# Ordering of the shared row scratch in the vector engine's layer-0 epilogue of a hand-synchronised four-layer GNN kernel

A Trainium2 kernel in raw Bass, reviewed for correctness before it was run.

## The reference

~~~python
import numpy as np
import jax
import jax.numpy as jnp
def _softmax(x, axis=-1):
    return jax.nn.softmax(x, axis=axis)
def _gelu(x):
    return jax.nn.gelu(x, approximate=True)
def _silu(x):
    return jax.nn.silu(x)
def _sigmoid(x):
    return jax.nn.sigmoid(x)
def _layernorm(x, axis=-1, eps=1e-5):
    m = jnp.mean(x, axis=axis, keepdims=True)
    v = jnp.var(x, axis=axis, keepdims=True)
    return (x - m) / jnp.sqrt(v + eps)
def _scatter_add(tgt, idx, src, axis=0):
    return tgt.at[idx].add(src)
def _segment_sum(src, seg, n):
    return jax.ops.segment_sum(src, seg, n)
kernel_name = 'mk_adj_preln_d4_adj_64_9318b7'
def setup_inputs(seed: int = 0):
    np.random.seed(seed)
    _w = jnp.asarray
    def _rec_inputs():
        import jax
        import jax.numpy as jnp
        _gk = jax.random.key(seed)
        x = 0.5001 + 0.2887 * jax.random.normal(jax.random.fold_in(_gk, 1), (4096, 64), jnp.float32)
        _w = (1.0 + jnp.arange(4096, dtype=jnp.float32)) ** -0.5
        _w = _w / _w.mean()
        _pij = jnp.clip(0.00390625 * _w[:, None] * _w[None, :], 0.0, 1.0)
        _a = jax.random.uniform(jax.random.fold_in(_gk, 2), (4096, 4096)) < _pij
        _a = jnp.logical_or(_a, jnp.eye(4096, dtype=bool))
        _af = _a.astype(jnp.float32)
        _af = _af * jax.random.uniform(jax.random.fold_in(_gk, 3), (4096, 4096), jnp.float32, 0.05, 1)
        adj = _af
        return x, adj
    x, adj = _rec_inputs()
    def _L0_gnn_setup():
        import jax, jax.numpy as jnp
        import numpy as np
        N = 10000
        DIM = 64
        F_CONST = 1.0
        B_CONST = 0.1
        R_CONST = 0.01
        key = jax.random.key(seed)
        k1, k2 = jax.random.split(key)
        t = jnp.zeros((1,), dtype=jnp.float32)
        x = jax.random.uniform(k1, (N, DIM), dtype=jnp.float32)
        A = jax.random.uniform(k2, (N, N), dtype=jnp.float32)
        return {'t': t, 'x': x, 'A': A}
    _L0_gnn_all = _L0_gnn_setup()
    _L0_gnn_in = {k: v for k, v in _L0_gnn_all.items() if k in ('t', )}
    del _L0_gnn_all
    def _L1_gnn_setup():
        import jax, jax.numpy as jnp
        import numpy as np
        HOP = 2
        N = 16384
        HIDDEN = 64
        key = jax.random.key(seed)
        k1, k2, k3 = jax.random.split(key, 3)
        user_embs = jax.random.normal(k1, (N, HIDDEN), dtype=jnp.float32)
        adj = jax.random.uniform(k2, (N, N), dtype=jnp.float32)
        limit = float(np.sqrt(6.0 / (2 * HIDDEN + HIDDEN)))
        W = jax.random.uniform(k3, (HOP, 2 * HIDDEN, HIDDEN), dtype=jnp.float32, minval=-limit, maxval=limit)
        return {'user_embs': user_embs, 'adj': adj, 'W': W}
    _L1_gnn_all = _L1_gnn_setup()
    _L1_gnn_in = {k: v for k, v in _L1_gnn_all.items() if k in ('W', )}
    del _L1_gnn_all
    def _L2_gnn_setup():
        import jax, jax.numpy as jnp
        import numpy as np
        N, D_IN, D_OUT = (8192, 64, 64)
        MAX_NEIGH = 100
        DECAY = 0.5
        key = jax.random.key(seed)
        k1, k2, k3, k4 = jax.random.split(key, 4)
        stdv = 1.0 / np.sqrt(D_OUT)
        inputs = {'input': jax.random.normal(k1, (N, D_IN), dtype=jnp.float32), 'adj': jax.random.randint(k2, (N, N), 0, 2).astype(jnp.float32), 'weight': jax.random.uniform(k3, (D_IN, D_OUT), minval=-stdv, maxval=stdv, dtype=jnp.float32), 'bias': jax.random.uniform(k4, (D_OUT,), minval=-stdv, maxval=stdv, dtype=jnp.float32)}
        return inputs
    _L2_gnn_all = _L2_gnn_setup()
    _L2_gnn_in = {k: v for k, v in _L2_gnn_all.items() if k in ('weight', 'bias', )}
    del _L2_gnn_all
    def _L3_gnn_setup():
        import jax, jax.numpy as jnp
        import numpy as np
        N, D, H = (16384, 64, 256)
        GAIN = 0.2
        key = jax.random.key(seed)
        ks = jax.random.split(key, 6)
        X = jax.random.normal(ks[0], (N, D), dtype=jnp.float32)
        t = jax.random.uniform(ks[1], (1,), dtype=jnp.float32)
        Wt = jax.random.uniform(ks[2], (N, N), dtype=jnp.float32)
        B = GAIN * jnp.eye(D, dtype=jnp.float32) + 0.01 * jax.random.normal(ks[3], (D, D), dtype=jnp.float32)
        W1 = jax.random.normal(ks[4], (D + 1, H), dtype=jnp.float32) * (1.0 / np.sqrt(D + 1))
        b1 = jnp.zeros((H,), dtype=jnp.float32)
        W2 = jax.random.normal(ks[5], (H, D), dtype=jnp.float32) * (1.0 / np.sqrt(H))
        b2 = jnp.zeros((D,), dtype=jnp.float32)
        return {'X': X, 't': t, 'Wt': Wt, 'B': B, 'W1': W1, 'b1': b1, 'W2': W2, 'b2': b2}
    _L3_gnn_all = _L3_gnn_setup()
    _L3_gnn_in = {k: v for k, v in _L3_gnn_all.items() if k in ('t', 'B', 'W1', 'b1', 'W2', 'b2', )}
    del _L3_gnn_all
    return {
        "x": x,
        "adj": adj,
        "L0_gnn_t": _L0_gnn_in["t"],
        "L1_gnn_W": _L1_gnn_in["W"],
        "L2_gnn_weight": _L2_gnn_in["weight"],
        "L2_gnn_bias": _L2_gnn_in["bias"],
        "L3_gnn_t": _L3_gnn_in["t"],
        "L3_gnn_B": _L3_gnn_in["B"],
        "L3_gnn_W1": _L3_gnn_in["W1"],
        "L3_gnn_b1": _L3_gnn_in["b1"],
        "L3_gnn_W2": _L3_gnn_in["W2"],
        "L3_gnn_b2": _L3_gnn_in["b2"],
    }
def reference(x, adj, L0_gnn_t, L1_gnn_W, L2_gnn_weight, L2_gnn_bias, L3_gnn_t, L3_gnn_B, L3_gnn_W1, L3_gnn_b1, L3_gnn_W2, L3_gnn_b2):
    import jax
    import jax.numpy as jnp
    def _L0_gnn_ref(t, x, A):
        import jax, jax.numpy as jnp
        import numpy as np
        N = 10000
        DIM = 64
        F_CONST = 1.0
        B_CONST = 0.1
        R_CONST = 0.01
        Ax = A @ x
        outer = R_CONST * jnp.sum(x * Ax, axis=1, keepdims=True)
        return F_CONST - B_CONST * x - outer
    def _L1_gnn_ref(user_embs, adj, W):
        import jax, jax.numpy as jnp
        import numpy as np
        HOP = 2
        N = 16384
        HIDDEN = 64
        x = user_embs
        for k in range(HOP):
            agg = adj @ x
            x = jnp.tanh(jnp.concatenate([agg, x], axis=1) @ W[k])
        return x
    def _L2_gnn_ref(input, adj, weight, bias):
        import jax, jax.numpy as jnp
        import numpy as np
        N, D_IN, D_OUT = (8192, 64, 64)
        MAX_NEIGH = 100
        DECAY = 0.5
        support = input @ weight
        mask = (adj != 0).astype(support.dtype)
        rank = jnp.cumsum(mask, axis=1)
        deg = rank[:, -1:]
        k = jnp.minimum(deg, float(MAX_NEIGH))
        pos = rank - (deg - k)
        w = mask * jnp.where(pos > 0, DECAY ** (k - pos), 0.0)
        out = w @ support + bias
        return out
    def _L3_gnn_ref(X, t, Wt, B, W1, b1, W2, b2):
        import jax, jax.numpy as jnp
        import numpy as np
        N, D, H = (16384, 64, 256)
        GAIN = 0.2
        n = X.shape[0]
        tcol = jnp.broadcast_to(t.reshape(1, 1), (n, 1))
        h = jnp.tanh(jnp.concatenate([X, tcol], axis=1) @ W1 + b1)
        u_intra = h @ W2 + b2
        XB = X @ B.T
        u_comm = Wt @ XB - jnp.sum(Wt, axis=1, keepdims=True) * XB
        return u_intra + u_comm
    h = jnp.maximum(_layernorm(x, axis=-1), 0.0)
    x = x + _L0_gnn_ref(L0_gnn_t, h, adj)
    h = jnp.maximum(_layernorm(x, axis=-1), 0.0)
    x = x + _L1_gnn_ref(h, adj, L1_gnn_W)
    h = jnp.maximum(_layernorm(x, axis=-1), 0.0)
    x = x + _L2_gnn_ref(h, adj, L2_gnn_weight, L2_gnn_bias)
    h = jnp.maximum(_layernorm(x, axis=-1), 0.0)
    x = x + _L3_gnn_ref(h, L3_gnn_t, adj, L3_gnn_B, L3_gnn_W1, L3_gnn_b1, L3_gnn_W2, L3_gnn_b2)
    return x
_drawn_inputs = setup_inputs
def setup_inputs(seed=0):
    import zlib
    import numpy as np
    out = dict(_drawn_inputs(seed))
    spreads = {'L3_gnn_b1': (0.0, 0.1), 'L3_gnn_b2': (0.0, 0.1)}
    factors = {}
    for name, (base, spread) in spreads.items():
        noise = np.random.default_rng([zlib.crc32(name.encode()), seed]).standard_normal(out[name].shape)
        drawn = base * np.exp(spread * noise) if base else spread * noise
        out[name] = jnp.asarray(drawn.astype(out[name].dtype))
    for name, factor in factors.items():
        out[name] = (out[name] * factor).astype(out[name].dtype)
    return out
~~~

## The kernel before

This version failed with a data race:

~~~text
RaceCondition: Single-core race (core 0)
WRITE(tS) without proper synchronization with prior op READ(tS) which is DVE instruction #226, but this WRITE is only synchronized with DVE instructions through #225.
Prior Instruction I-2963 : DVE TensorScalarPtr wait:S[rows_scaled]>=7 out=[dt.float32@X1_set+1536:[[2048, 128], [1, 256]]] in=[dt.float32@tS_set:[[256, 128], [1, 256]], 0, 8] op0=AluOpType.max reverse0=False op1=AluOpType.mult reverse1=False apply_transpose=False is_tensor_scalar_addr=False is_scalar_tensor_tensor=False is_tensor_tensor_scan=False negate_second_output=False  update:S[h_ready]++1
Current Instruction I-2965 : DVE TensorTensor wait:S[nat_evac]>=8 out=[dt.float32@tS_set:[[256, 128], [1, 256]]] in=[dt.float32@X0_set+1792:[[2048, 128], [1, 256]], dt.float32@natS_set:[[260, 128], [1, 256]]] op=AluOpType.mult  update:S[link]++1
~~~

~~~python
from contextlib import ExitStack
import numpy as np
import concourse.bass as bass
from concourse import mybir
ALU = mybir.AluOpType
ACT = mybir.ActivationFunctionType
AX_X = mybir.AxisListType.X
F32 = mybir.dt.float32
F16 = mybir.dt.float16
BF16 = mybir.dt.bfloat16
U16 = mybir.dt.uint16
P = 128
N = 4096
D = 64
NT = N // P
W = 512
NC = N // W
TQ = 2
NQ = NT // TQ
BLK = TQ * W
CH = 4 * D
EPS = 1e-5
PRO_GROUPS = 4
SCRATCH = 1024
L0, L1A, L1B, L2, L3 = range(5)
SWEEPS = (L0, L1A, L1B, L3)
def cached_qs(c):
    if c == 0:
        return (0, 1, 2, 3, 4)
    return (0, 3, 6, 9, 12) if c % 2 == 0 else (0, 4, 8, 12)
CACHE_SLOT = {}
for _c in range(NC):
    for _q in cached_qs(_c):
        CACHE_SLOT[_c, _q] = len(CACHE_SLOT)
NSLOTS = len(CACHE_SLOT)
MOST_CACHED = max(len(cached_qs(_c)) for _c in range(NC))
def cached_before(c, i):
    return sum(len(cached_qs(k)) > i for k in range(c))
def order(p):
    return range(NQ - 1, -1, -1) if p == L2 else range(NQ)
LAND = 6
LOADS = [(p, c, q) for p in range(5) for c in range(NC) for q in order(p) if (c, q) not in CACHE_SLOT]
LOAD_NO = {what: i for i, what in enumerate(LOADS)}
SCALE = 4096.0
NEIGH = 100
BIT = 128.0
L2_UNSCALE = 2.0 ** (127 - NEIGH) / SCALE
COLS = {}
_at = 0
for _name, _n in (("wagg0", D), ("wx0", D), ("wagg1", D), ("wx1", D), ("l2w", D), ("bT", D), ("w1", 256),
                  ("w2", 2 * D), ("w1t", 2), ("b1", 2), ("t", 1), ("bias", D), ("b2", D),
                  ("ident", P), ("join", D), ("ones", 1)):
    COLS[_name] = (_at, _at + _n)
    _at += _n
NCOLS = _at
def sweep_no(p, c, i=NQ - 1):
    return NQ * (NC * SWEEPS.index(p) + c) + i
def nat_no(p, c, i=0):
    return {L0: c, L1A: 8 + c, L1B: 16 + 2 * c + i, L2: 32 + 2 * c + i, L3: 48 + c}[p]
def copied_no(p, c, i=0):
    return {L0: c, L1B: 8 + 2 * c + i, L2: 24 + c, L3: 32 + c}[p]
def tr_no(p, c, i=0):
    return {L1A: c, L1B: 8 + 2 * c + i, L2: 24 + c, L3: 32 + c}[p]
def row_no(p, c):
    return {L0: c, L1B: 8 + c, L2: 16 + c, L3: 24 + c}[p]
def norm_no(p, c):
    return PRO_GROUPS + row_no(p, c)
HELD = 2
WRING = 4
def weigh_order(c):
    pairs = list(range(NQ))
    return pairs[HELD:14] + pairs[:HELD] + pairs[14:] if c == 0 else pairs
def weigh_no(c, pair):
    return NQ * c + weigh_order(c).index(pair)
def weight_slot(c, pair):
    if c == 0 and pair < HELD:
        return WRING + pair
    return (NQ * c + pair - HELD) % WRING
def weight_before(c, pair):
    g = NQ * c + pair - WRING
    return (g // NQ, g % NQ) if g >= HELD else None
LATE = (8,)
HT_PE = {L1B: 5, L2: 6}
HT_ACT = {L1B: 6, L2: 7}
ROW_STAGES = {"rows": 0, "centre": 2, "variance": 3, "norm": 5, "transpose": 5, "transposed": 9, "hidden": 9,
              "tanh0": 13, "tanh1": 14, "intra": 15}
ROW_STAGES_00 = {"rows": 9, "centre": 12, "variance": 14}
ROW_STAGES_0 = {"norm": 0, "transpose": 0, "transposed": 4, "hidden": 4, "tanh0": 7, "tanh1": 8, "intra": 9}
ROW_STAGES_1 = {"rows": 2, "centre": 5, "variance": 6, "norm": 8, "transpose": 8, "transposed": 11, "hidden": 11,
                "tanh0": 14, "tanh1": 15, "intra": 15}
STAGES_L1B = {0: 1, 1: 3, 3: 7, 4: 8, 5: 10, 6: 14, 7: 15}
QUICK = {L1A: {0: 0, 1: 1, 3: 4, 4: 5, 5: 6, 6: 7, 7: 9}, L1B: {0: 0, 1: 1, 3: 4},
         L2: {3: 2, 4: 3, 5: 5, 6: 7, 7: 8, 8: 8},
         L3: {0: 1, 1: 1, 2: 3, 4: 3, 5: 5, 6: 6, 7: 10, 8: 12}}
SUM_STAGES = {"sums": 3, "summed": 7, "result": 11, "store": 13}
SUM_STAGES_0 = {"sums": 10, "summed": 11, "result": 12, "store": 13}
def stages_after(p, c, b, before, before2):
    def at_block(stages, e):
        return [(k, e) for k, at in stages.items() if at == b]
    if p != L0 and c == 0:
        found = at_block(QUICK[p], before)
        return found + at_block(ROW_STAGES_00, (p, c)) if p == L3 else found
    if p == L3:
        if c == 1:
            return at_block(ROW_STAGES_0, before) + at_block(SUM_STAGES_0, before) + at_block(ROW_STAGES_1, (p, c))
        return at_block(SUM_STAGES, before) + at_block(ROW_STAGES, (p, c))
    if p == L1B:
        return at_block({8: 2}, before2) if before2 and b == 2 else at_block(STAGES_L1B, before)
    found = []
    if b % 2 and before:
        if before2 and p == L2 and 8 + b // 2 in LATE:
            found.append((8 + b // 2, before2))
        found.append((b // 2, before))
    return found
def early_stages(p, c, before, before2):
    if p == L3 and c == 0:
        return [(k, before2) for k in LATE]
    if p == L2 and c == 0:
        return [(8, before2), (0, before), (1, before)]
    return []
def last_stages(before):
    return [(k, before) for k in SUM_STAGES]
def sweep_steps(step, finish):
    for p in range(5):
        for c in range(NC):
            before = (p, c - 1) if c else ((p - 1, NC - 1) if p else None)
            before2 = (p, c - 2) if c > 1 else ((p - 1, NC - 2) if p and c == 0 else None)
            step(p, c, before, before2)
    finish((L3, NC - 1))
def gnn_kernel(nc, x_in, adj_in, wts_in, tri_in, out):
    x1_d = nc.dram_tensor("x1_rows", (P, NT * D), F32, kind="Internal").ap()
    x2_d = nc.dram_tensor("x2_rows", (P, NT * D), F32, kind="Internal").ap()
    x3_d = nc.dram_tensor("x3_rows", (P, NT * D), F32, kind="Internal").ap()
    rows_from = {L0: x_in, L1B: x1_d, L2: x2_d, L3: x3_d}
    rows_to = {L0: x1_d, L1B: x2_d, L2: x3_d, L3: out}
    with ExitStack() as ctx:
        def sb(name, shape, dt):
            return ctx.enter_context(nc.sbuf_tensor(name, shape, dt))
        def psum(name, shape, dt):
            return ctx.enter_context(nc.psum_tensor(name, shape, dt))
        def sem(name):
            return ctx.enter_context(nc.semaphore(name))
        cache = sb("cache", [P, NSLOTS * BLK], F32)
        land = sb("land", [P, LAND, BLK], F32)
        X = [sb(f"X{i}", [P, NT * D], F32) for i in range(2)]
        uS = sb("uS", [P, 8 * W], BF16)
        wS = sb("wS", [P, (WRING + HELD) * 2 * W], F16)
        wts = sb("wts", [P, NCOLS], F32)
        triA = sb("triA", [P, P], BF16)
        triB = sb("triB", [P, P], BF16)
        accS = sb("accS", [P, W], F32)
        accBS = sb("accBS", [P, W], F32)
        natS = sb("natS", [P, CH + 4], F32)
        xin = sb("xin", [P, CH], F32)
        zS = sb("zS", [P, CH], F32)
        tS = sb("tS", [P, CH], F32)
        hS = sb("hS", [P, CH], F32)
        sideS = sb("sideS", [P, 2 * CH], F32)
        rowsum = sb("rowsum", [P, NT], F32)
        st = sb("st", [P, 16], F32)
        var = sb("var", [P, 8], F32)
        rstd = sb("rstd", [P, 8], F32)
        power = sb("power", [P, 8], F32)
        hbias = sb("hbias", [P, 2], F32)
        totals = uS[:, :].bitcast(F32)
        hidS = uS[:, :].bitcast(F32)[:, 0:2 * W]
        late_at = NSLOTS - 9
        x_all = cache[:, late_at * BLK:(late_at + 2) * BLK]
        pro = cache[:, (late_at + 2) * BLK:(late_at + 4) * BLK]
        pro_sq = cache[:, (late_at + 4) * BLK:(late_at + 6) * BLK]
        tri_f = cache[:, (late_at + 6) * BLK:(late_at + 7) * BLK]
        pro_stats = tri_f[:, 2 * P:2 * P + 4 * NT]
        def pro_stat(k, g, n=1):
            return pro_stats[:, k * NT + g * 8:k * NT + (g + n) * 8]
        def pro_group(t, g, n=1):
            return t[:, g * 8 * D:(g + n) * 8 * D]
        accA = psum("accA", [P, 2, W], F32)
        spare = psum("spare", [P, 4, W], F32)
        hidden_p = spare[:, 2:4, :]
        nat = psum("nat", [P, W], F32)
        tr = psum("tr", [P, W], F32)
        landed = [sem(f"landed{i}") for i in range(LAND)]
        cached_in = [sem(f"cached_in{i}") for i in range(MOST_CACHED)]
        wts_in_s, tri_in_s, x_in_s = sem("wts_in"), sem("tri_in"), sem("x_in")
        swept = sem("swept")
        totalled = sem("totalled")
        acc_evac = sem("acc_evac")
        nat_done, nat_evac, copy_used = sem("nat_done"), sem("nat_evac"), sem("copy_used")
        tr_done, tr_evac = sem("tr_done"), sem("tr_evac")
        h_ready = sem("h_ready")
        x_first, x_ready = sem("x_first"), sem("x_ready")
        hi_rows, rows_split = sem("hi_rows"), sem("rows_split")
        link = sem("link")
        const_ready = sem("const_ready")
        rows_in, rows_out = sem("rows_in"), sem("rows_out")
        rows_used, rows_ready = sem("rows_used"), sem("rows_ready")
        var_ready, rstd_ready = sem("var_ready"), sem("rstd_ready")
        mean_ready, centred = sem("mean_ready"), sem("centred")
        squared, scaled = sem("squared"), sem("scaled")
        power_ready = sem("power_ready")
        u_ready = sem("u_ready")
        tri_done = sem("tri_done")
        w_ready, w_used = sem("w_ready"), sem("w_used")
        rows_centred, rows_squared, rows_scaled = sem("rows_centred"), sem("rows_squared"), sem("rows_scaled")
        side_step, side_ready = sem("side_step"), sem("side_ready")
        hidden_done, hidden_ready = sem("hidden_done"), sem("hidden_ready")
        intra_done = sem("intra_done")
        def wt(name, rows=P, lo=0, hi=None, at=0):
            a, b = COLS[name]
            return wts[at:at + rows, a + lo:(b if hi is None else a + hi)]
        def tile(x, t):
            return x[:, t * D:(t + 1) * D]
        def chunk(x, c):
            return x[:, c * CH:(c + 1) * CH]
        def halves(c, lo):
            v = X[1][:, c * CH:(c + 1) * CH].bitcast(F16).rearrange("p (t w) -> p t w", w=2 * D)
            return v[:, :, lo:lo + D]
        def tile16(t):
            return X[1][:, t * D:(t + 1) * D].bitcast(F16)
        def block_of(p, c, q):
            if (c, q) in CACHE_SLOT:
                at = CACHE_SLOT[c, q]
                return cache[:, at * BLK:(at + 1) * BLK]
            return land[:, LOAD_NO[p, c, q] % LAND, :]
        def wait_landed(eng, p, c, q):
            if (c, q) not in CACHE_SLOT:
                n = LOAD_NO[p, c, q]
                eng.wait_ge(landed[n % LAND], 16 * (n // LAND + 1))
            elif p == L0:
                i = cached_qs(c).index(q)
                eng.wait_ge(cached_in[i], 16 * (cached_before(c, i) + 1))
        def weights(c, pair):
            at = weight_slot(c, pair)
            return wS[:, at * 2 * W:(at + 1) * 2 * W]
        def rows4(t):
            return t[:, 0:CH].rearrange("p (t d) -> p t d", d=D)
        def spread(col):
            return col.rearrange("p (t o) -> p t o", o=1).to_broadcast([P, col.shape[1], D])
        def over_tiles(name):
            return wt(name).rearrange("p (o d) -> p o d", o=1).to_broadcast([P, 4, D])
        block = ctx.enter_context(nc.Block())
        @block.sync
        def _(sp):
            sp.dma_start(x_all, x_in).then_inc(x_in_s, 16)
            sp.dma_start(wts[:, :], wts_in).then_inc(wts_in_s, 16)
            sp.dma_start(tri_f[:, 0:2 * P], tri_in).then_inc(tri_in_s, 16)
            def step(p, c, before, before2):
                for q in order(p):
                    rows = adj_in[(c * NQ + q) * P:(c * NQ + q + 1) * P, :]
                    if (c, q) in CACHE_SLOT:
                        if p == L0:
                            i = cached_qs(c).index(q)
                            if CACHE_SLOT[c, q] >= late_at:
                                sp.wait_ge(swept, sweep_no(L0, 0) + 1)
                            if c:
                                sp.wait_ge(cached_in[i], 16 * cached_before(c, i))
                            sp.dma_start(block_of(p, c, q), rows).then_inc(cached_in[i], 16)
                        continue
                    n = LOAD_NO[p, c, q]
                    if n >= LAND:
                        pp, pc, pq = LOADS[n - LAND]
                        if pp == L2:
                            sp.wait_ge(u_ready, NT * pc + 2 * (NQ - 1 - pq) + 2)
                        else:
                            sp.wait_ge(swept, sweep_no(pp, pc, pq) + 1)
                        if pp == L0:
                            sp.wait_ge(totalled, NQ * pc + pq + 1)
                    sp.dma_start(block_of(p, c, q), rows).then_inc(landed[n % LAND], 16)
            sweep_steps(step, lambda before: None)
        @block.gpsimd
        def _(pool):
            def inverse_root(number, ntile, out=rstd, of=var):
                pool.wait_ge(var_ready, number + 1)
                nc.gpsimd.tensor_tensor(out[:, 0:ntile], of[:, 0:ntile], power[:, 0:ntile], ALU.pow)\
                    .then_inc(rstd_ready, 1)
            def layernorm(p, c):
                m = row_no(p, c)
                pool.wait_ge(rows_centred, m + 1)
                nc.gpsimd.tensor_tensor(hS[:, :], tS[:, :], tS[:, :], ALU.mult).then_inc(rows_squared, 1)
                inverse_root(norm_no(p, c), 4)
                pool.wait_ge(rstd_ready, norm_no(p, c) + 1)
                nc.gpsimd.tensor_tensor(rows4(tS), rows4(tS), spread(rstd[:, 0:4]), ALU.mult).then_inc(rows_scaled, 1)
            def side(c):
                out = sideS[:, (c % 2) * CH:(c % 2 + 1) * CH]
                if c >= 2:
                    pool.wait_ge(copy_used, copied_no(L3, c - 1))
                pool.wait_ge(nat_evac, nat_no(L2, c, 1) + 1)
                pool.wait_ge(rows_in, (row_no(L3, c) + 1) * 16)
                nc.gpsimd.tensor_tensor(rows4(out), rows4(chunk(X[0], c)), spread(rowsum[:, c * 4:(c + 1) * 4]),
                                        ALU.mult).then_inc(side_step, 1)
                pool.wait_ge(side_step, 2 * c + 1)
                nc.gpsimd.tensor_tensor(out, out, xin[:, :], ALU.add).then_inc(side_step, 1)
                pool.wait_ge(side_step, 2 * c + 2)
                nc.gpsimd.tensor_tensor(rows4(out), rows4(out), over_tiles("b2"), ALU.add).then_inc(side_ready, 1)
            def split_rows(c):
                hi, lo = halves(c, 0), halves(c, D)
                pool.wait_ge(nat_evac, nat_no(L1B, c, 1) + 1)
                nc.gpsimd.tensor_copy(hi, rows4(natS)).then_inc(hi_rows, 1)
                pool.wait_ge(hi_rows, c + 1)
                nc.gpsimd.tensor_tensor(lo, rows4(natS), hi, ALU.subtract).then_inc(copy_used, 1)
            def step(p, c, before, before2):
                if p == L3 and c == 1:
                    layernorm(L3, 0)
                    side(0)
                elif before and before[0] in (L0, L1B, L2):
                    layernorm(*before)
                    if before[0] == L1B:
                        split_rows(before[1])
                if p == L3 and c:
                    layernorm(p, c)
                    side(c)
            nc.gpsimd.memset(power[:, :], -0.5).then_inc(power_ready, 1)
            pool.wait_ge(power_ready, 1)
            inverse_root(0, 8)
            pool.wait_ge(mean_ready, 1)
            for g in range(1, PRO_GROUPS):
                z, t = (pro_group(a, g).rearrange("p (t d) -> p t d", d=D) for a in (x_all, pro))
                nc.gpsimd.tensor_tensor(t, z, spread(pro_stat(1, g)), ALU.add).then_inc(centred, 1)
            for g in range(1, PRO_GROUPS):
                inverse_root(g, 8, pro_stat(3, g), pro_stat(2, g))
            sweep_steps(step, lambda before: None)
        @block.scalar
        def _(act):
            def xin_read(p, c):
                if p == L0:
                    act.wait_ge(rows_used, c + 1)
                elif p == L3:
                    act.wait_ge(side_ready, c + 1)
                else:
                    act.wait_ge(copy_used, copied_no(p, c, 0) + 1)
            def epilogue(at, e):
                p, c = e
                if at == ("rows" if p == L3 else 0) and p in rows_from:
                    if c:
                        xin_read(p, c - 1)
                    elif p != L0:
                        xin_read({L1B: L0, L2: L1B, L3: L2}[p], NC - 1)
                    act.dma_start(xin[:, :], chunk(rows_from[p], c)).then_inc(rows_in, 16)
                if at == {L2: 0, L3: "sums"}.get(p, 1):
                    if p == L2:
                        act.wait_ge(w_used, NQ * (c + 1))
                    elif p == L3:
                        act.wait_ge(intra_done, c + 1)
                        act.wait_ge(swept, sweep_no(p, c) + 1)
                    else:
                        act.wait_ge(swept, sweep_no(p, c) + 1)
                    if nat_no(p, c):
                        act.wait_ge(nat_done, nat_no(p, c))
                    if p == L2:
                        last = nc.scalar.activation(accS[:, :], accA[:, c % 2, :], ACT.Copy, scale=L2_UNSCALE)
                    else:
                        last = nc.scalar.activation(accS[:, :], accA[:, c % 2, :], ACT.Copy)
                    last.then_inc(acc_evac, 1)
                    if p in (L1A, L1B):
                        act.wait_ge(tr_done, tr_no(p, c, 0) + 1)
                        nc.scalar.activation(accBS[:, 0:W // 2], tr[:, 0:W // 2], ACT.Copy).then_inc(tr_evac, 1)
                if at == {L2: 2, L3: "summed"}.get(p, 3):
                    n = nat_no(p, c, 0)
                    act.wait_ge(nat_done, n + 1)
                    if p == L1A:
                        nc.scalar.activation(chunk(X[0], c), nat[:, 0:CH], ACT.Tanh).then_inc(nat_evac, 1)
                    else:
                        if copied_no(p, c):
                            act.wait_ge(copy_used, copied_no(p, c))
                        width = CH + 4 if p == L0 else CH
                        nc.scalar.activation(natS[:, 0:width], nat[:, 0:width],
                                             ACT.Tanh if p == L1B else ACT.Copy).then_inc(nat_evac, 1)
                if at == ("transposed" if p == L3 else HT_ACT.get(p, None)):
                    act.wait_ge(tr_done, tr_no(p, c, 1 if p == L1B else 0) + 1)
                    nc.scalar.activation(accBS[0:D, 0:W // 2], tr[0:D, 0:W // 2], ACT.Copy)
                    nc.scalar.activation(accBS[0:D, W // 2:W], tr[D:2 * D, 0:W // 2], ACT.Copy).then_inc(tr_evac, 1)
                if at == 8 and p in (L1B, L2):
                    act.wait_ge(nat_done, nat_no(p, c, 1) + 1)
                    if p == L1B:
                        act.wait_ge(copy_used, copied_no(p, c, 1))
                        nc.scalar.activation(natS[:, 0:CH], nat[:, 0:CH], ACT.Copy, scale=SCALE).then_inc(nat_evac, 1)
                    else:
                        nc.scalar.activation(chunk(X[0], c), nat[:, 0:CH], ACT.Copy).then_inc(nat_evac, 1)
                if p == L3 and at in ("tanh0", "tanh1"):
                    h = int(at[-1])
                    act.wait_ge(hidden_done, c + 1)
                    if h == 0 and c:
                        act.wait_ge(intra_done, c)
                    nc.scalar.activation(hidS[:, h * W:(h + 1) * W], hidden_p[:, h, :], ACT.Tanh,
                                         bias=hbias[:, h:h + 1]).then_inc(hidden_ready, 1)
                if at == ("store" if p == L3 else 7) and p in rows_to:
                    if p in (L1B, L3):
                        act.wait_ge(copy_used, copied_no(p, c, 0) + 1)
                    else:
                        act.wait_ge(rows_ready, (c if p == L0 else NC + c) + 1)
                    act.dma_start(chunk(rows_to[p], c), zS[:, :]).then_inc(rows_out, 16)
            def main(p, c, b):
                if p == L2:
                    act.wait_ge(tri_done, NQ * c + b + 1)
                    earlier = weight_before(c, b)
                    if earlier:
                        act.wait_ge(w_used, weigh_no(*earlier) + 1)
                    k = b % 2
                    nc.scalar.activation(weights(c, b).bitcast(U16),
                                         spare[:, 2 * k:2 * k + 2, :].rearrange("p a b -> p (a b)"), ACT.Relu)\
                        .then_inc(w_ready, 1)
            def step(p, c, before, before2):
                for k, e in early_stages(p, c, before, before2):
                    epilogue(k, e)
                for b in range(NQ):
                    main(p, c, b)
                    for k, e in stages_after(p, c, b, before, before2):
                        epilogue(k, e)
            def finish(before):
                for k, e in last_stages(before):
                    epilogue(k, e)
                act.wait_ge(rows_out, 16 * 4 * NC)
            for g in range(1, PRO_GROUPS):
                act.wait_ge(centred, g)
                nc.scalar.activation(pro_group(pro_sq, g), pro_group(pro, g), ACT.Square).then_inc(squared, 1)
            for g in range(1, PRO_GROUPS):
                act.wait_ge(scaled, g)
                nc.scalar.activation(pro_group(X[0], g), pro_group(pro, g), ACT.Relu, scale=float(np.sqrt(D)))\
                    .then_inc(x_ready, 1)
            sweep_steps(step, finish)
        @block.vector
        def _(dve):
            class Links:
                def __init__(self):
                    self.n = 0
                def __call__(self, ins):
                    ins.then_inc(link, 1)
                    self.n += 1
                    dve.wait_ge(link, self.n)
            L = Links()
            def centre(z, t, ntile):
                zv, tv = (a.rearrange("p (t d) -> p t d", d=D) for a in (z, t))
                L(nc.vector.tensor_reduce(st[:, 0:ntile], zv, AX_X, ALU.add))
                return nc.vector.scalar_tensor_tensor(out=tv, in0=spread(st[:, 0:ntile]), scalar=-1.0 / D, in1=zv,
                                                      op0=ALU.mult, op1=ALU.add)
            def variance(s0, ntile):
                L(nc.vector.tensor_reduce(st[:, 8:8 + ntile], s0.rearrange("p (t d) -> p t d", d=D), AX_X, ALU.add))
                nc.vector.tensor_scalar(var[:, 0:ntile], st[:, 8:8 + ntile], D * EPS, None, ALU.add)\
                    .then_inc(var_ready, 1)
            def centre_rows(z):
                centre(z, tS[:, :], 4).then_inc(rows_centred, 1)
            def variance_rows(p, c):
                dve.wait_ge(rows_squared, row_no(p, c) + 1)
                variance(hS[:, :], 4)
            def norm_rows(p, c, to):
                dve.wait_ge(rows_scaled, row_no(p, c) + 1)
                nc.vector.tensor_scalar(to, tS[:, :], 0.0, float(np.sqrt(D)), ALU.max, ALU.mult).then_inc(h_ready, 1)
            def epilogue(at, e):
                p, c = e
                if p == L1A:
                    return
                k = row_no(p, c)
                def sums_in():
                    dve.wait_ge(nat_evac, nat_no(p, c, 0) + 1)
                def rows_in_sbuf():
                    dve.wait_ge(rows_in, (k + 1) * 16)
                def rows_written():
                    if k:
                        dve.wait_ge(rows_out, k * 16)
                if p == L0:
                    here = chunk(X[0], c)
                    if at == 3:
                        sums_in()
                        L(nc.vector.tensor_tensor(tS[:, :], here, natS[:, 0:CH], ALU.mult))
                        L(nc.vector.tensor_reduce(st[:, 0:4], rows4(tS), AX_X, ALU.add))
                        nc.vector.tensor_scalar(rowsum[:, c * 4:(c + 1) * 4], natS[:, CH:CH + 4], -1.0, None, ALU.mult)\
                            .then_inc(copy_used, 1)
                    if at == 4:
                        L(nc.vector.tensor_scalar(st[:, 8:12], st[:, 0:4], -0.01, 1.0, ALU.mult, ALU.add))
                        rows_in_sbuf()
                        rows_written()
                        nc.vector.scalar_tensor_tensor(out=tS[:, :], in0=here, scalar=-0.1,
                                                       in1=xin[:, :], op0=ALU.mult, op1=ALU.add).then_inc(rows_used, 1)
                        dve.wait_ge(rows_used, k + 1)
                        nc.vector.tensor_tensor(rows4(zS), rows4(tS), spread(st[:, 8:12]), ALU.add)\
                            .then_inc(rows_ready, 1)
                    if at == 5:
                        dve.wait_ge(rows_ready, c + 1)
                        centre_rows(zS[:, :])
                    if at == 6:
                        variance_rows(p, c)
                    if at == 7:
                        norm_rows(p, c, chunk(X[1], c))
                elif p in (L1B, L2):
                    at = at - 1 if p == L2 else at
                    if at == 3:
                        sums_in()
                        rows_in_sbuf()
                        rows_written()
                        new = zS if p == L1B else tS
                        nc.vector.tensor_tensor(new[:, :], xin[:, :], natS[:, 0:CH], ALU.add).then_inc(copy_used, 1)
                        dve.wait_ge(copy_used, copied_no(p, c, 0) + 1)
                        if p == L2:
                            nc.vector.tensor_tensor(rows4(zS), rows4(tS), over_tiles("bias"), ALU.add)\
                                .then_inc(rows_ready, 1)
                            dve.wait_ge(rows_ready, NC + c + 1)
                        centre_rows(zS[:, :])
                    if at == 4:
                        variance_rows(p, c)
                    if at == 5:
                        norm_rows(p, c, hS[:, :])
                else:
                    side = sideS[:, (c % 2) * CH:(c % 2 + 1) * CH]
                    if at == "centre":
                        rows_in_sbuf()
                        dve.wait_ge(tr_evac, tr_no(p, c, 0))
                        centre_rows(xin[:, :])
                    if at == "variance":
                        variance_rows(p, c)
                    if at == "norm":
                        norm_rows(p, c, hS[:, :])
                    if at == "result":
                        sums_in()
                        rows_written()
                        dve.wait_ge(side_ready, c + 1)
                        nc.vector.tensor_tensor(zS[:, :], side, natS[:, 0:CH], ALU.add).then_inc(copy_used, 1)
            def main(p, c, b):
                if p == L0:
                    wait_landed(dve, p, c, b)
                    total = totals[:, (c % 2) * BLK:(c % 2 + 1) * BLK]
                    if b:
                        dve.wait_ge(totalled, NQ * c + b)
                        nc.vector.tensor_tensor(total, total, block_of(p, c, b), ALU.add).then_inc(totalled, 1)
                    else:
                        if c >= 2:
                            dve.wait_ge(nat_done, nat_no(L0, c - 2) + 1)
                        nc.vector.tensor_copy(total, block_of(p, c, b)).then_inc(totalled, 1)
                if p == L2:
                    q = NQ - 1 - b
                    wait_landed(dve, p, c, q)
                    if c == 0 and b == 0:
                        dve.wait_ge(nat_done, nat_no(L0, NC - 1) + 1)
                    for i in range(TQ):
                        t = TQ * b + i
                        k = TQ - 1 - i
                        u = uS[:, (t % 8) * W:(t % 8 + 1) * W]
                        of = block_of(p, c, q)[:, k * W:(k + 1) * W]
                        if t >= 8 or c:
                            dve.wait_ge(tri_done, NQ * c + (t - 7) // 2 + 1)
                        if t == 0:
                            nc.vector.tensor_scalar(u, of, 0.0, None, ALU.not_equal).then_inc(u_ready, 1)
                        else:
                            earlier = uS[:, ((t - 1) % 8) * W:((t - 1) % 8 + 1) * W]
                            dve.wait_ge(u_ready, NT * c + t)
                            nc.vector.scalar_tensor_tensor(out=u, in0=of, scalar=0.0, in1=earlier,
                                                           op0=ALU.not_equal, op1=ALU.add).then_inc(u_ready, 1)
            def step(p, c, before, before2):
                for k, e in early_stages(p, c, before, before2):
                    epilogue(k, e)
                for b in range(NQ):
                    main(p, c, b)
                    for k, e in stages_after(p, c, b, before, before2):
                        epilogue(k, e)
            def finish(before):
                for k, e in last_stages(before):
                    epilogue(k, e)
            t, s0 = pro_group(pro, 0), pro_group(pro_sq, 0)
            dve.wait_ge(x_in_s, 16)
            L(centre(pro_group(x_all, 0), t, 8))
            L(nc.vector.tensor_tensor(s0, t, t, ALU.mult))
            variance(s0, 8)
            L(nc.vector.tensor_reduce(pro_stat(0, 1, PRO_GROUPS - 1),
                                      pro_group(x_all, 1, PRO_GROUPS - 1).rearrange("p (t d) -> p t d", d=D), AX_X,
                                      ALU.add))
            nc.vector.tensor_scalar(pro_stat(1, 1, PRO_GROUPS - 1), pro_stat(0, 1, PRO_GROUPS - 1), -1.0 / D, None,
                                    ALU.mult).then_inc(mean_ready, 1)
            dve.wait_ge(rstd_ready, 1)
            tv = t.rearrange("p (t d) -> p t d", d=D)
            L(nc.vector.tensor_tensor(tv, tv, spread(rstd[:, 0:8]), ALU.mult))
            nc.vector.tensor_scalar(pro_group(X[0], 0), t, 0.0, float(np.sqrt(D)), ALU.max, ALU.mult).then_inc(x_first, 1)
            for g in range(1, PRO_GROUPS):
                dve.wait_ge(squared, g)
                L(nc.vector.tensor_reduce(pro_stat(0, g), pro_group(pro_sq, g).rearrange("p (t d) -> p t d", d=D), AX_X,
                                          ALU.add))
                nc.vector.tensor_scalar(pro_stat(2, g), pro_stat(0, g), D * EPS, None, ALU.add).then_inc(var_ready, 1)
            for g in range(1, PRO_GROUPS):
                t = pro_group(pro, g).rearrange("p (t d) -> p t d", d=D)
                dve.wait_ge(rstd_ready, g + 1)
                nc.vector.tensor_tensor(t, t, spread(pro_stat(3, g)), ALU.mult).then_inc(scaled, 1)
            dve.wait_ge(wts_in_s, 16)
            dve.wait_ge(tri_in_s, 16)
            nc.vector.tensor_copy(triA[:, :], tri_f[:, 0:P])
            nc.vector.tensor_copy(triB[:, :], tri_f[:, P:2 * P])
            nc.vector.scalar_tensor_tensor(out=hbias[:, :], in0=wt("w1t"), scalar=wt("t"), in1=wt("b1"),
                                           op0=ALU.mult, op1=ALU.add).then_inc(const_ready, 1)
            sweep_steps(step, finish)
        @block.tensor
        def _(pe):
            def nat_free(n):
                if n:
                    pe.wait_ge(nat_evac, n)
            def tr_free(n):
                if n:
                    pe.wait_ge(tr_evac, n)
            def transposed(of):
                for j in (0, 2, 1, 3):
                    half = (j // 2) * D
                    last = nc.tensor.matmul(tr[half:half + D, (j % 2) * P:(j % 2 + 1) * P], of(j), wt("ident"),
                                            start=True, stop=True)
                last.then_inc(tr_done, 1)
            def epilogue(at, e):
                p, c = e
                if at == 0 and p in (L1A, L1B):
                    tr_free(tr_no(p, c, 0))
                    transposed(lambda j: tile(X[p % 2], 4 * c + j))
                if at == ("sums" if p == L3 else 1):
                    nat_free(nat_no(p, c, 0))
                    pe.wait_ge(acc_evac, NC * p + c + 1)
                    if p in (L1A, L1B):
                        pe.wait_ge(tr_evac, tr_no(p, c, 0) + 1)
                        k = 0 if p == L1A else 1
                        for j in range(4):
                            o = nat[:, j * D:(j + 1) * D]
                            half = (j // 2) * D
                            nc.tensor.matmul(o, accS[:, j * P:(j + 1) * P], wt(f"wagg{k}"), start=True, stop=False)
                            last = nc.tensor.matmul(o, accBS[half:half + D, (j % 2) * P:(j % 2 + 1) * P],
                                                    wt(f"wx{k}", D, at=half), start=False, stop=True)
                    else:
                        for j in range(4):
                            last = nc.tensor.matmul(nat[:, j * D:(j + 1) * D], accS[:, j * P:(j + 1) * P],
                                                    wt("join"), start=True, stop=True)
                        if p == L0:
                            pe.wait_ge(totalled, NQ * (c + 1))
                            for j in range(4):
                                for k in range(TQ):
                                    at_k = (c % 2) * BLK + k * W + j * P
                                    last = nc.tensor.matmul(nat[:, CH + j:CH + j + 1], totals[:, at_k:at_k + P],
                                                            wt("ones"), start=(k == 0), stop=(k == TQ - 1))
                    last.then_inc(nat_done, 1)
                if at == ("transpose" if p == L3 else HT_PE.get(p, None)):
                    tr_free(tr_no(p, c, 1 if p == L1B else 0))
                    pe.wait_ge(h_ready, row_no(p, c) + 1)
                    transposed(lambda j: tile(hS, j))
                if at == {L1B: 6, L2: 8}.get(p):
                    nat_free(nat_no(p, c, 1))
                    pe.wait_ge(tr_evac, tr_no(p, c, 1 if p == L1B else 0) + 1)
                    w = wt("l2w" if p == L1B else "bT", D)
                    for j in range(4):
                        last = nc.tensor.matmul(nat[:, j * D:(j + 1) * D], accBS[0:D, j * P:(j + 1) * P], w,
                                                start=True, stop=True)
                    last.then_inc(nat_done, 1)
                if at == "hidden":
                    pe.wait_ge(tr_evac, tr_no(p, c, 0) + 1)
                    if c:
                        pe.wait_ge(hidden_ready, 2 * c)
                    for h in range(2):
                        last = nc.tensor.matmul(hidden_p[:, h, :], wt("w1", D, h * P, (h + 1) * P), accBS[0:D, :],
                                                start=True, stop=True)
                    last.then_inc(hidden_done, 1)
                if at == "intra":
                    pe.wait_ge(hidden_ready, 2 * c + 2)
                    for h in range(2):
                        last = nc.tensor.matmul(accA[h * D:(h + 1) * D, c % 2, :], wt("w2", P, h * D, (h + 1) * D),
                                                hidS[:, h * W:(h + 1) * W], start=False, stop=True)
                    last.then_inc(intra_done, 1)
            def rows_ready_for(p, part):
                if p == L0:
                    if part < 2:
                        pe.wait_ge(x_first, 1)
                    else:
                        pe.wait_ge(x_ready, part // 2)
                elif p == L1A:
                    pe.wait_ge(h_ready, row_no(L0, part) + 1)
                else:
                    pe.wait_ge(nat_evac, (nat_no(L1A, part) if p == L1B else nat_no(L2, part, 1)) + 1)
            def main(p, c, b, before):
                if p == L2:
                    triangle(c, b)
                    if c == 0:
                        if b == HELD + 2:
                            pe.wait_ge(rows_split, NC - 1)
                        if b >= HELD + 2:
                            weigh(c, b - 2)
                        if b == 15:
                            pe.wait_ge(rows_split, NC)
                            for held in range(HELD):
                                weigh(c, held)
                    elif b >= 2:
                        weigh(c, b - 2)
                    else:
                        weigh(c - 1, 14 + b)
                    return
                wait_landed(pe, p, c, b)
                if c == 0 and b % 2 == 0:
                    rows_ready_for(p, b // 2)
                of = block_of(p, c, b)
                for k in range(TQ):
                    last = nc.tensor.matmul(accA[k * D:(k + 1) * D, c % 2, :], tile(X[p % 2], TQ * b + k),
                                            of[:, k * W:(k + 1) * W], start=(b == 0), stop=(b == NQ - 1 and p != L3))
                last.then_inc(swept, 1)
            def triangle(c, pair):
                pe.wait_ge(u_ready, NT * c + 2 * pair + 2)
                if pair >= 2 or c:
                    pe.wait_ge(w_ready, NQ * c + pair - 1)
                for i in range(2):
                    t = 2 * pair + i
                    o = spare[:, 2 * (pair % 2) + i, :]
                    last = nc.tensor.matmul(o, triA[:, :], uS[:, (t % 8) * W:(t % 8 + 1) * W],
                                            start=True, stop=(t == 0))
                    if t:
                        last = nc.tensor.matmul(o, triB[:, :], uS[:, ((t - 1) % 8) * W:((t - 1) % 8 + 1) * W],
                                                start=False, stop=True)
                last.then_inc(tri_done, 1)
            def weigh(c, pair):
                pe.wait_ge(w_ready, NQ * c + pair + 1)
                first = 2 * weigh_order(c)[0]
                for i in range(2):
                    t = 2 * pair + i
                    w = weights(c, pair)[:, i * W:(i + 1) * W].bitcast(BF16)
                    last = nc.tensor.matmul(accA[:, c % 2, :], tile16(NT - 1 - t), w,
                                            start=(t == first), stop=(t == NT - 1))
                last.then_inc(w_used, 1)
            def step(p, c, before, before2):
                for k, e in early_stages(p, c, before, before2):
                    epilogue(k, e)
                s = NC * p + c
                if s >= 2:
                    pe.wait_ge(acc_evac, s - 1)
                if p == L3 and c == 0:
                    for pair in (14, 15):
                        weigh(before[1], pair)
                for b in range(NQ):
                    main(p, c, b, before)
                    for k, e in stages_after(p, c, b, before, before2):
                        epilogue(k, e)
            def finish(before):
                for k, e in last_stages(before):
                    epilogue(k, e)
            pe.wait_ge(const_ready, 1)
            sweep_steps(step, finish)
def kernel(x, adj, L0_gnn_t, L1_gnn_W, L2_gnn_weight, L2_gnn_bias, L3_gnn_t, L3_gnn_B, L3_gnn_W1,
           L3_gnn_b1, L3_gnn_W2, L3_gnn_b2):
    import concourse.bacc as bacc
    from concourse.bass_utils import run_bass_kernel_spmd
    def host(a):
        return np.asarray(a)
    x_rows = np.ascontiguousarray(host(x).reshape(NT, P, D).transpose(1, 0, 2)).reshape(P, NT * D)
    blocks = np.ascontiguousarray(host(adj).reshape(NC, W, NQ, TQ, P).transpose(0, 2, 4, 3, 1))
    blocks = blocks.reshape(NC * NQ * P, BLK)
    wts = np.zeros((P, NCOLS), np.float32)
    def put(name, a):
        lo, hi = COLS[name]
        wts[0:a.shape[0], lo:hi] = a
    for k in range(2):
        for h in range(2):
            lo, hi = COLS[f"wagg{k}"]
            wts[h * D:(h + 1) * D, lo:hi] = host(L1_gnn_W)[k, 0:D]
            lo, hi = COLS[f"wx{k}"]
            wts[h * D:(h + 1) * D, lo:hi] = host(L1_gnn_W)[k, D:2 * D]
    put("l2w", host(L2_gnn_weight))
    put("bT", host(L3_gnn_B).T)
    put("w1", host(L3_gnn_W1)[0:D])
    put("w2", host(L3_gnn_W2).reshape(2, P, D).transpose(1, 0, 2).reshape(P, 2 * D))
    put("w1t", host(L3_gnn_W1)[D].reshape(2, P).T)
    put("b1", host(L3_gnn_b1).reshape(2, P).T)
    put("t", np.broadcast_to(host(L3_gnn_t).reshape(1, 1), (P, 1)))
    put("bias", np.broadcast_to(host(L2_gnn_bias).reshape(1, D), (P, D)))
    put("b2", np.broadcast_to(host(L3_gnn_b2).reshape(1, D), (P, D)))
    put("ident", np.eye(P, dtype=np.float32))
    eye = np.eye(D, dtype=np.float32)
    put("join", np.concatenate([eye, eye], 0))
    put("ones", np.ones((P, 1), np.float32))
    i, j = np.arange(P)[:, None], np.arange(P)[None, :]
    tri_a = np.where(i > j, -BIT, np.where(i == j, NEIGH * BIT, 0.0)).astype(np.float32)
    tri_b = np.float32(-BIT) - tri_a
    tri = np.concatenate([tri_a, tri_b], 1)
    nc = bacc.Bacc("TRN2", target_bir_lowering=False, num_devices=1, dynamic_dma_scratch_size=SCRATCH)
    arrays = {"x_rows": x_rows, "adj_blocks": blocks, "weights": wts, "triangles": tri}
    args = [nc.dram_tensor(n, a.shape, mybir.dt.from_np(a.dtype), kind="ExternalInput").ap()
            for n, a in arrays.items()]
    out = nc.dram_tensor("out_rows", (P, NT * D), F32, kind="ExternalOutput").ap()
    gnn_kernel(nc, *args, out)
    r = run_bass_kernel_spmd(nc, [arrays], core_ids=[0])
    got = r.results[0]["out_rows"]
    return np.ascontiguousarray(got.reshape(P, NT, D).transpose(1, 0, 2)).reshape(N, D)
~~~

## The change

The kernel runs four pre-norm graph layers as five adjacency sweeps. Five engine programs are ordered by hand-placed semaphores, and each sweep's row epilogue overlaps the next sweep. The scratch `tS` is shared by the layer-0 dot product, the centring, the in-place scaling on the Pool engine and the final ReLU. The change makes the layer-0 epilogue wait on `h_ready` for the previous chunk before its first write of `tS`, so that write follows the previous chunk's last read even when no sweep work lies between them.

~~~diff
--- before.py
+++ after.py
@@ -460,8 +460,10 @@
                 if p == L0:
                     here = chunk(X[0], c)
                     if at == 3:
                         sums_in()
+                        if c:
+                            dve.wait_ge(h_ready, row_no(p, c - 1) + 1)
                         L(nc.vector.tensor_tensor(tS[:, :], here, natS[:, 0:CH], ALU.mult))
                         L(nc.vector.tensor_reduce(st[:, 0:4], rows4(tS), AX_X, ALU.add))
                         nc.vector.tensor_scalar(rowsum[:, c * 4:(c + 1) * 4], natS[:, CH:CH + 4], -1.0, None, ALU.mult)\
                             .then_inc(copy_used, 1)
~~~

## The check

The check is the build for the chip, then a run in the instruction-level simulator with its race detector on. The run must end, and the outputs must be finite and agree with the reference within bounds. The ways it can end:

A. it passes
B. a data race: two accesses to the same memory (SBUF, PSUM or DRAM) that nothing orders, a PSUM bank conflict among them
C. a semaphore race: a wait that different increments can meet, or an increment or clear that is not ordered with a wait and can change what the wait sees
D. deadlock or hang: instructions wait on each other for ever, whether the build finds the cycle, the simulator stops, or the run times out
E. NaN or inf turns up in an output or on the way
F. wrong values: finite, but they differ from the reference by more than the check allows
G. a read of memory that was never written or still holds another tile's data, or an access out of bounds
H. the build refuses the kernel: no space, an operand or instruction that the hardware rules do not allow, or a check of the builder such as low-precision accumulation
I. the chip stops the program with an error

## The review, before the run

**The changed wait.** `dve.wait_ge(h_ready, row_no(p, c - 1) + 1)` asks for `c` in layer 0. Only `norm_rows` increments `h_ready`, once per chunk, earlier in the same DVE stream. The value is always reachable, and no second source can satisfy it.

For c = 7 it waits for 7, which is the increment of the instruction that read `tS` in the reported race. Earlier chunks were ordered by the `totalled` waits in between. Chunk 7's epilogue runs in the L1A sweep, where DVE has no main work. The wait also covers `st`, `zS` and `var`. The reported race is closed.

**Other writes of `tS`, not reached by the earlier run.**
- L1B and L2: `centre_rows` follows `sums_in()`. That `nat_evac` count comes after the previous chunk's second `nat` evacuation, hence after PE's wait on `h_ready`. Safe.
- L1B chunk 0: `nat_evac` >= 17 follows PE's L1A wait for `h_ready` >= 8. Safe.
- L3: `dve.wait_ge(tr_evac, tr_no(p, c, 0))` follows the previous transpose. Safe.

**Other buffers through L1B.**
- `hS`: Pool squares after `rows_centred`, and PE's previous transposes precede that through `nat_evac`. Safe.
- `rstd`, `var`: the four prologue increments match `PRO_GROUPS`, and reuse is ordered by `rows_scaled`. Safe.
- `natS`, `copy_used`: DVE and Pool alternate at 8+2c and 9+2c, and ACT waits between them. Safe.
- `xin`, `zS`: guarded by `xin_read` and `rows_out`. The DRAM read-back inherits `rows_out` through DVE. Safe.
- `accS`, `accBS`, `nat`, `tr`: each reuse waits on `nat_done`, `nat_evac` or `tr_evac`, and groups in a bank do not interleave. Safe.
- `uS` over `totals`: `nat_done` >= 8 precedes the first L2 write. Safe.
- Landing slots: one semaphore per slot, with reuse behind `swept`, `totalled` or `u_ready`. Safe.

**Increments against waits at the start of L2.** This place deserves the least trust. PE's `main` for L2, chunk 0 contains `if b == HELD + 2: pe.wait_ge(rows_split, NC - 1)` and, at block 15, `pe.wait_ge(rows_split, NC)`. These ask for 7 and 8.

`rows_split` is created beside `hi_rows`, but no engine increments it. Its natural producer is `split_rows`. There the copy ends in `.then_inc(hi_rows, 1)` and the subtraction in `.then_inc(copy_used, 1)`. That `copy_used` increment is itself needed by `copied_no(L1B, c, 1)`, so it cannot stand in. No other `then_inc` in the kernel names `rows_split`.

**How far the run gets.** With HELD = 2 the wait falls at b = 4.
- PE issues triangles 0 to 4, so `tri_done` reaches 5, and then PE waits for a count that stays 0.
- ACT's block 5 needs `tri_done` >= 6 and stops.
- DVE at t = 17 needs (17-7)//2+1 = 6 and stops.
- SP's loads stop behind `u_ready`.
- Pool finishes the L1B layernorm for chunk 7, then waits in `split_rows` for a `nat_evac` count that never comes.

No engine can move and no output row is stored. The earlier run stopped in the L1A sweep, so it never met this wait. The new line does not touch it.

**Could something fail sooner?** No unordered pair turned up in L1A, L1B or the first five L2 blocks. The build accepted the same instructions before; the change adds only a wait. PSUM use is 2 + 4 + 1 + 1 = 8 banks. `hi` holds values scaled by 4096, which should stay below the fp16 limit.

Chances: A 2%, B 5%, C 1%, D 90%, E 0.5%, F 0.5%, G 0.5%, H 0.4%, I 0.1%.

Forecast: D.

## The result

The version failed with a data race.

~~~text
PsumBankConflict: PSUM bank conflict (core 0): PE WRITE(nat) and the earlier PE WRITE(nat) both use PSUM bank 6, partitions 0-31, and nothing orders them: the earlier instruction is PE instruction #400 and engine PE is only synchronized with PE instructions through #392. PSUM collision: two Tensor Engine matmuls from different row tiles (stationary operands at SBUF partitions 0 and 64, tiling mode 64x128) write the same PSUM bank quadrant (partitions 0-127 and 0-127) without ordering. The PE array runs different row tiles of one tiling mode concurrently; on trn2 this is NRT error 1004 (PSUM_COLLISION) at 4 or more fp32 columns per matmul and silently wrong sums at 1-2 columns. Order the two with a semaphore wait, or put them on different banks. (neuron-cc's scheduler fences such pairs, in a pass concourse does not run; Tile serializes the accesses to each PSUM bank.)
Prior Instruction I-4793 :  PE Matmult out=[dt.float32@nat_set+64:[[512, 128], [1, 64]]] in=[dt.float32@wts_set+64:[[1094, 64], [1, 64]], dt.float32@accBS_set+128:[[512, 64], [1, 128]]] start_tensor_calc=False stop_tensor_calc=True tile_size=(64, 128) tile_position=(0, 0) 
Current Instruction I-4795 :  PE Matmult out=[dt.float32@nat_set+128:[[512, 128], [1, 64]]] in=[dt.float32@wts_set+70080:[[1094, 64], [1, 64]], dt.float32@accBS_set+32768:[[512, 64], [1, 128]]] start_tensor_calc=False stop_tensor_calc=True tile_size=(64, 128) tile_position=(64, 0) 
  Fi
~~~

## The repair

A later version passed the same check. Against the failing version:

~~~diff
--- before.py
+++ after.py
@@ -189,7 +189,7 @@
         tr_done, tr_evac = sem("tr_done"), sem("tr_evac")
         h_ready = sem("h_ready")
         x_first, x_ready = sem("x_first"), sem("x_ready")
-        hi_rows, rows_split = sem("hi_rows"), sem("rows_split")
+        hi_rows = sem("hi_rows")
         link = sem("link")
         const_ready = sem("const_ready")
         rows_in, rows_out = sem("rows_in"), sem("rows_out")
@@ -205,9 +205,9 @@
         side_step, side_ready = sem("side_step"), sem("side_ready")
         hidden_done, hidden_ready = sem("hidden_done"), sem("hidden_ready")
         intra_done = sem("intra_done")
-        def wt(name, rows=P, lo=0, hi=None, at=0):
+        def wt(name, rows=P, lo=0, hi=None):
             a, b = COLS[name]
-            return wts[at:at + rows, a + lo:(b if hi is None else a + hi)]
+            return wts[0:rows, a + lo:(b if hi is None else a + hi)]
         def tile(x, t):
             return x[:, t * D:(t + 1) * D]
         def chunk(x, c):
@@ -328,6 +328,9 @@
                     act.wait_ge(side_ready, c + 1)
                 else:
                     act.wait_ge(copy_used, copied_no(p, c, 0) + 1)
+            def untwist():
+                nc.scalar.activation(accBS[0:D, 0:W // 2], tr[0:D, 0:W // 2], ACT.Copy)
+                nc.scalar.activation(accBS[0:D, W // 2:W], tr[D:2 * D, 0:W // 2], ACT.Copy).then_inc(tr_evac, 1)
             def epilogue(at, e):
                 p, c = e
                 if at == ("rows" if p == L3 else 0) and p in rows_from:
@@ -353,7 +356,7 @@
                     last.then_inc(acc_evac, 1)
                     if p in (L1A, L1B):
                         act.wait_ge(tr_done, tr_no(p, c, 0) + 1)
-                        nc.scalar.activation(accBS[:, 0:W // 2], tr[:, 0:W // 2], ACT.Copy).then_inc(tr_evac, 1)
+                        untwist()
                 if at == {L2: 2, L3: "summed"}.get(p, 3):
                     n = nat_no(p, c, 0)
                     act.wait_ge(nat_done, n + 1)
@@ -367,8 +370,7 @@
                                              ACT.Tanh if p == L1B else ACT.Copy).then_inc(nat_evac, 1)
                 if at == ("transposed" if p == L3 else HT_ACT.get(p, None)):
                     act.wait_ge(tr_done, tr_no(p, c, 1 if p == L1B else 0) + 1)
-                    nc.scalar.activation(accBS[0:D, 0:W // 2], tr[0:D, 0:W // 2], ACT.Copy)
-                    nc.scalar.activation(accBS[0:D, W // 2:W], tr[D:2 * D, 0:W // 2], ACT.Copy).then_inc(tr_evac, 1)
+                    untwist()
                 if at == 8 and p in (L1B, L2):
                     act.wait_ge(nat_done, nat_no(p, c, 1) + 1)
                     if p == L1B:
@@ -613,10 +615,9 @@
                         k = 0 if p == L1A else 1
                         for j in range(4):
                             o = nat[:, j * D:(j + 1) * D]
-                            half = (j // 2) * D
                             nc.tensor.matmul(o, accS[:, j * P:(j + 1) * P], wt(f"wagg{k}"), start=True, stop=False)
-                            last = nc.tensor.matmul(o, accBS[half:half + D, (j % 2) * P:(j % 2 + 1) * P],
-                                                    wt(f"wx{k}", D, at=half), start=False, stop=True)
+                            last = nc.tensor.matmul(o, accBS[0:D, j * P:(j + 1) * P], wt(f"wx{k}", D),
+                                                    start=False, stop=True)
                     else:
                         for j in range(4):
                             last = nc.tensor.matmul(nat[:, j * D:(j + 1) * D], accS[:, j * P:(j + 1) * P],
@@ -670,11 +671,11 @@
                     triangle(c, b)
                     if c == 0:
                         if b == HELD + 2:
-                            pe.wait_ge(rows_split, NC - 1)
+                            pe.wait_ge(copy_used, copied_no(L1B, NC - 2, 1) + 1)
                         if b >= HELD + 2:
                             weigh(c, b - 2)
                         if b == 15:
-                            pe.wait_ge(rows_split, NC)
+                            pe.wait_ge(copy_used, copied_no(L1B, NC - 1, 1) + 1)
                             for held in range(HELD):
                                 weigh(c, held)
                     elif b >= 2:
~~~

## Which parts matter

Each of these was run through the same check:

- only the part of the repair at lines 331 to 356 (from `def epilogue(at, e):`) of the failing version: failed with a data race, as before
- only the part of the repair at lines 616 to 619 (from `half = (j // 2) * D`) of the failing version: read memory that it had not written, or went out of bounds ("RuntimeError: Attempt to read data for sbuf tensor accBS (id: 16) accessed memory that's uninitialized")
- only the part of the repair at lines 673 to 677 (from `pe.wait_ge(rows_split, NC - 1)`) of the failing version: failed with a data race, as before
- the repair without its part at lines 192 to 192 (from `hi_rows, rows_split = sem("hi_rows"), sem("rows_split")`) of the failing version: passed the check
- the repair without its part at lines 208 to 210 (from `def wt(name, rows=P, lo=0, hi=None, at=0):`) of the failing version: passed the check
- the repair without its part at lines 370 to 371 (from `nc.scalar.activation(accBS[0:D, 0:W // 2], tr[0:D, 0:W // 2], ACT.Copy`) of the failing version: passed the check

## Why

**The fault.** It lies in the PE program's stage 1 for L1A and L1B, which the change did not touch. The loop over `j` takes `half = (j // 2) * D`. It then issues a matmul on `accBS[half:half + D, (j % 2) * P:(j % 2 + 1) * P]` with `wt(f"wx{k}", D, at=half)`.

For j = 0 and 1 both operands start at SBUF partition 0. For j = 2 and 3 they start at partition 64. These are two row tiles of the 64x128 mode. All four write `nat`, which is one PSUM bank, on all 128 partitions. No semaphore wait stands inside the loop. The checker does not count PE's program order as ordering such a pair.

**Reading the message.**
- The prior instruction writes `nat_set+64`, so j = 1. The current one writes `nat_set+128`, so j = 2.
- The weight offset 70080 is 64*1094 + 64, which is partition 64 at column 64. That column is `wx0`, so the layer is L1A.
- The `accBS` offset 32768 is 64*512, which is partition 64, column 0.

**The count.** Counting only PE matmuls from 1:

| Work | Matmuls | Last number |
|---|---|---|
| eight L0 sweeps | 8*32 = 256 | |
| their epilogues | 8*(4+8) = 96 | 352 |
| L1A chunk 0 sweep | 32 | 384 |
| L1A chunk 1, blocks 0 and 1 | 4 | 388 |
| stage 0 transposes of chunk 0 | 4 | 392 |
| blocks 2 and 3 | 4 | 396 |
| stage 1: `wagg`, `wx`, `wagg`, `wx` | 4 | 400 |

So #400 is the j = 1 `wx` matmul of L1A chunk 0, issued after block 3 of chunk 1. The number 392 is the last transpose. PE knows of it through `pe.wait_ge(tr_evac, tr_no(p, c, 0) + 1)`, because ACT raises `tr_evac` only after waiting on `tr_done`. Nothing later has been waited on when j = 2 is issued. The full-height `wagg` matmul between the two did not count as ordering.

The earlier version stopped on `tS` at L0 chunk 7, whose epilogue runs in the L1A chunk 0 sweep. The new wait let this run reach the next chunk.

**The cure.** Two parts work together.
- In ACT, `untwist()` replaces the single copy `accBS[:, 0:W // 2]`. It puts both halves of `tr` side by side in `accBS[0:D, 0:W]`.
- In PE, the second matmul becomes `accBS[0:D, j * P:(j + 1) * P]` with `wt(f"wx{k}", D)`. All four then use row tile 0, and no pair of differing row tiles remains.

This removes the conflict itself; it does not hide it from the checker. The price is one more ACT instruction per chunk of L1A and L1B.

The part runs agree. The ACT part alone still failed with a data race, since PE still used two row tiles. The PE part alone read unwritten `accBS`: the old copy filled only columns 0 to 255, while j = 2 now reads from column 256.

**The other lines.** Leaving out any one of these still passed: the removal of the `rows_split` declaration, the removal of `at` from `wt`, and the call to `untwist()` for the later transpose.

The edit of the `rows_split` waits has nothing to do with this message; alone it failed with a data race, as before. By the code it removes a second fault. No `then_inc` names `rows_split`, so the L2 wait for 7 could never be met. The repair waits for `copy_used` at 22 and 24 instead, which `split_rows` raises for chunks 6 and 7.

**Not settled.** The repair without the `rows_split` edit was not run, so that hang is read from the code only. A semaphore wait between j = 1 and j = 2, as the message suggests, was not run either.

## On a chip

Not settled: the Trainium skill, page "PSUM — Partial Sum Buffer", reports that two TensorE writes from different row tiles of one tiling mode into one bank and quadrant raise error 1004 at four or more fp32 columns, and each write here has 64, but a full-height `wagg` matmul stands between the two. No run shows whether the full-height matmul between the two keeps them apart on silicon.

## The review in hindsight

The review chose D, giving B 5%. The step that went wrong is "each reuse waits on `nat_done`, `nat_evac` or `tr_evac`, and groups in a bank do not interleave. Safe." It checked reuse between stages and the order of accumulation groups. It did not ask whether PE's own writes inside one stage are ordered against each other.

The lines `half = (j // 2) * D` and `wt(f"wx{k}", D, at=half)`, beside the single output bank `nat`, show two row tiles writing the same partitions with no wait. "No unordered pair turned up in L1A" rests on the same omission.

The `rows_split` finding holds by the code: no engine increments it, and the repair replaces those waits. That hang lies in L2, after the L1A conflict, so it could not come first. The remark that the `copy_used` increment "cannot stand in" hides the easy remedy: the repair waits on exactly that count.

## What to carry to other kernels

For PE writes into one PSUM bank, check the start partition of each stationary operand as well as the flags and the waits. Two matmuls of one tiling mode with fewer than 128 rows whose operands start at different SBUF partitions, such as 0 and 64 here, use different row tiles, and program order is not enough to keep their writes to the same bank and quadrant apart. When one race is removed, look next at the code that the run will now reach first. A certain hang further on does not decide the first failure.
